# A change to a kernel

A Trainium2 kernel in raw Bass. Each change is traced through the code before it is run; then its result is given, and at the end why.

## The inputs

From the reference program:

~~~python
kernel_name = 'mk_sandwich_d1_jaxref_r8_9cdc19'
_drawn_inputs = setup_inputs
def setup_inputs(seed: int=0):
    np.random.seed(seed)
    _w = jnp.asarray
    def _L0_attn_setup():
        import jax, jax.numpy as jnp
        import numpy as np
        EPS = 1e-08
        def rms_norm(x, scale):
            d = x.shape[-1]
            norm = jnp.linalg.norm(x, ord=2, axis=-1, keepdims=True)
            rms = norm * d ** (-0.5)
            return scale * (x / (rms + EPS))
        key = jax.random.key(seed)
        ks = jax.random.split(key, 4)
        B, N, C, H = (2, 256, 128, 16)
        hd = C // H
        x = jax.random.normal(ks[0], (B, N, C), dtype=jnp.float32)
        Wqkv = jax.random.normal(ks[1], (C, 3 * C), dtype=jnp.float32) * C ** (-0.5)
        Wproj = jax.random.normal(ks[2], (C, C), dtype=jnp.float32) * C ** (-0.5)
        bproj = jnp.zeros((C,), dtype=jnp.float32)
        q_scale = jnp.ones((hd,), dtype=jnp.float32)
        k_scale = jnp.ones((hd,), dtype=jnp.float32)
        return {'x': x, 'Wqkv': Wqkv, 'Wproj': Wproj, 'bproj': bproj, 'q_scale': q_scale, 'k_scale': k_scale}
    _L0_attn_in = _L0_attn_setup()
    def _L0_ffn_setup():
        import jax, jax.numpy as jnp
        import numpy as np
        E, K = (8, 2)
        DM, DE = (128, 352)
        B, S = (1, 256)
        EPS = 1e-06
        def _rmsnorm(x, w):
            var = jnp.mean(jnp.square(x), axis=-1, keepdims=True)
            return x * jax.lax.rsqrt(var + EPS) * w
        key = jax.random.key(seed)
        kx, kg, k1, k2, k3 = jax.random.split(key, 5)
        def kaiming_uniform(k, shape, fan_in):
            bound = 1.0 / np.sqrt(fan_in)
            return jax.random.uniform(k, shape, jnp.float32, -bound, bound)
        return {'x': jax.random.normal(kx, (B, S, DM), jnp.float32), 'gate_w': kaiming_uniform(kg, (E, DM), DM), 'rms_w': jnp.ones((DM,), jnp.float32), 'W1': kaiming_uniform(k1, (E, DE, DM), DE * DM), 'W2': kaiming_uniform(k2, (E, DE, DM), DE * DM), 'W3': kaiming_uniform(k3, (E, DM, DE), DM * DE)}
    _L0_ffn_in = _L0_ffn_setup()
    _d = {'L0_attn_x': _L0_attn_in['x'], 'L0_attn_Wqkv': _L0_attn_in['Wqkv'], 'L0_attn_Wproj': _L0_attn_in['Wproj'], 'L0_attn_bproj': _L0_attn_in['bproj'], 'L0_attn_q_scale': _L0_attn_in['q_scale'], 'L0_attn_k_scale': _L0_attn_in['k_scale'], 'L0_ffn_gate_w': _L0_ffn_in['gate_w'], 'L0_ffn_rms_w': _L0_ffn_in['rms_w'], 'L0_ffn_W1': _L0_ffn_in['W1'], 'L0_ffn_W2': _L0_ffn_in['W2'], 'L0_ffn_W3': _L0_ffn_in['W3']}
    _x0 = _d['L0_attn_x']
    _d['L0_attn_x'] = jax.random.normal(jax.random.fold_in(jax.random.key(seed), 1), (4, 512, 128), dtype=_x0.dtype)
    del _x0
    return _d
def setup_inputs(seed=0):
    import zlib
    import numpy as np
    out = dict(_drawn_inputs(seed))
    spreads = {'L0_attn_bproj': (0.0, 0.1),
     'L0_attn_q_scale': (1.0, 0.2),
     'L0_attn_k_scale': (1.0, 0.2),
     'L0_ffn_rms_w': (1.0, 0.6)}
    factors = {'L0_ffn_gate_w': 47.621, 'L0_ffn_W1': 44.297, 'L0_ffn_W2': 43.579, 'L0_ffn_W3': 43.438}
    for name, (base, spread) in spreads.items():
        noise = np.random.default_rng([zlib.crc32(name.encode()), seed]).standard_normal(out[name].shape)
        drawn = base * np.exp(spread * noise) if base else spread * noise
        out[name] = jnp.asarray(drawn.astype(out[name].dtype))
    for name, factor in factors.items():
        out[name] = (out[name] * factor).astype(out[name].dtype)
    return out
~~~

## The kernel

This version passes the check below. Parts that the changes do not touch are left out, as marked.

~~~python
import concourse.bass as bass
from concourse import mybir
from contextlib import ExitStack
F32 = mybir.dt.float32
F16 = mybir.dt.float16
U32 = mybir.dt.uint32
ALU = mybir.AluOpType
ACT = mybir.ActivationFunctionType
AX = mybir.AxisListType
P = 128
B, N, C = 4, 512, 128
T = N // P
H, HD = 16, 8
G = H // 4
E, DE = 8, 352
PARTS = [(0, 128), (128, 128), (256, 96)]
TILES = E * len(PARTS)
UNITS = G * T
# ... lines 19 to 37 stand in the diff
        return self.base + self.names.index(name)
class Steps:
    def __init__(self, eng, sem, b, per):
        self.eng, self.sem, self.b, self.per, self.n = eng, sem, b, per, 0
    def do(self, instruction):
        self.n += 1
        assert self.n <= self.per
        instruction.then_inc(self.sem, 1)
    def wait(self):
        self.eng.wait_ge(self.sem, self.b * self.per + self.n)
def layers(nc, x, wqkv, wproj, bproj, q_scale, k_scale, gate_wT, rms_w, w1T, w2T, w3T, out):
    with ExitStack() as ctx:
        def sb(name, shape, dt=F32):
            return ctx.enter_context(nc.sbuf_tensor(name, shape, dt))
        def sem(name):
            return ctx.enter_context(nc.semaphore(name))
        stream = sb("stream", [P, B * T, C])
        wqkv_sb = sb("wqkv_sb", [P, 3 * C])
# ... lines 56 to 60 left out
        qks = sb("qks", [P, H * HD])
        w_raw = sb("w_raw", [P, 2, E * DE])
        w_hi = sb("w_hi", [P, 2, E * DE], F16)
        w_lo = sb("w_lo", [P, 2, E * DE], F16)
        w3 = sb("w3", [P, E, 3, C])
        gw = sb("gw", [P, E])
        gw_hi = sb("gw_hi", [P, E], F16)
        gw_lo = sb("gw_lo", [P, E], F16)
        ident = sb("ident", [P, P])
        ident16 = sb("ident16", [P, P], F16)
        expert_no = sb("expert_no", [P, E])
        half = sb("half", [P, T * 2 * H])
        neg_half = sb("neg_half", [P, T])
        qks_neg = sb("qks_neg", [P, H * HD])
        qks_max = sb("qks_max", [P, 1])
# ... lines 76 to 81 stand in the diff
        var_eps = sb("var_eps", [P, T])
        rstd = sb("rstd", [P, T])
        xn = sb("xn", [P, T, C])
        xnT = sb("xnT", [P, N])
        qkv = sb("qkv", [P, T, 3 * C])
        squares = sb("squares", [P, T, 2 * C])
# ... lines 88 to 92 left out
        qn = sb("qn", [P, T * H, HD])
        kn = sb("kn", [P, T, H * HD])
        kw = sb("kw", [P, T * H, HD])
        stack = sb("stack", [P, 2, T * H, 2, 2, HD], F16)
        qkT = sb("qkT", [P, 2 * G, N], F16)
        v_ext = sb("v_ext", [P, T * H, 32])
        PR = 8
        probs = sb("probs", [P, PR, N])
        oT = sb("oT", [P, N])
        recip = sb("recip", [P, T, 4])
        attn = sb("attn", [P, T, C])
        attnT = sb("attnT", [P, N])
        z = sb("z", [P, T, C])
        zn = sb("zn", [P, T, C])
        p_stats = sb("p_stats", [P, T, 6])
        p_moments = sb("p_moments", [P, T, 2])
        p_var = sb("p_var", [P, T])
# ... lines 110 to 116 stand in the diff
        logit = sb("logit", [P, T, E])
        top = sb("top", [P, T, E])
        top_at = sb("top_at", [P, T, E], U32)
        top_no = sb("top_no", [P, T, 2])
        gap = sb("gap", [P, T])
        e2 = sb("e2", [P, T])
        e_sum = sb("e_sum", [P, T])
        e_inv = sb("e_inv", [P, T])
        w_top = sb("w_top", [P, 2, T])
        w_a = sb("w_a", [P, T, E])
        w_b = sb("w_b", [P, T, E])
        route = sb("route", [P, B, T * E])
        route_now = sb("route_now", [P, T * E])
        th = sb("th", [P, 2, N])
        act2 = sb("act2", [P, 2, N])
        HR = 3
        hid = sb("hid", [P, HR, N])
        acc = sb("acc", [P, T, C])
        f_stats = sb("f_stats", [P, T, 6])
        f_moments = sb("f_moments", [P, T, 2])
        f_var = sb("f_var", [P, T])
        f_rstd = sb("f_rstd", [P, T])
# ... lines 139 to 148 stand in the diff
            sem(n) for n in ("ident_zero", "ident", "ident16", "constants", "v_zero"))
        s_c = sem("constant_steps")
        s_split = sem("weights_split")
        s_full, s_free = sem("misc_full"), sem("misc_free")
# ... lines 153 to 163 stand in the diff
        s_route_now = sem("route_now")
# ... lines 165 to 170 stand in the diff
            return ap[:, bass.ds(b * T + t, 1), :].rearrange("p a c -> p (a c)")
        def batch_of(ap, b):
            if isinstance(b, int):
                return ap[:, b, :]
            return ap[:, bass.ds(b, 1), :].rearrange("p a n -> p (a n)")
        def some(b):
            return not isinstance(b, int) or b > 0
        def iterations(eng, run):
            run(None, None, 0)
            run(0, None, 1)
            with eng.Fori(1, B - 1) as b:
                run(b, b - 1, b + 1)
            run(B - 1, B - 2, None)
            run(None, B - 1, None)
        @block.sync
# ... lines 186 to 192 stand in the diff
            sp.dma_start(wproj_sb[:, :], wproj).then_inc(s_attn_w, 16)
            sp.dma_start(bproj_sb[:, :], bproj).then_inc(s_attn_w, 16)
            sp.dma_start(rms_sb[:, :], rms_w).then_inc(s_attn_w, 16)
            sp.dma_start(gw[:, :], gate_wT).then_inc(s_ffn_w, 16)
            sp.dma_start(w_raw[:, 0, :], w1T).then_inc(s_ffn_w, 16)
            sp.dma_start(w_raw[:, 1, :], w2T).then_inc(s_ffn_w, 16)
            for i, (first, rows_i) in enumerate(PARTS):
                sp.dma_start(w3[0:rows_i, :, i, :],
                             w3T[:, first:first + rows_i, :].rearrange("e p m -> p e m")).then_inc(s_w3, 16)
            def store(b):
                sp.wait_ge(s_result, b + 1)
                dst = out[b] if isinstance(b, int) else out[bass.ds(b, 1)].rearrange("a n c -> (a n) c")
                sp.dma_start(dst.rearrange("(t p) c -> p t c", p=P), result[:, :, :]).then_inc(s_out, 16)
            def run(att, ffn, prep):
# ... lines 207 to 218 stand in the diff
            pool.iota(expert_no[:, :], [[1, E]], base=0, channel_multiplier=0,
                      allow_small_or_imprecise_dtypes=True).then_inc(s_const, 1)
            pool.memset(v_ext[:, :, :], 0.0).then_inc(s_vzero, 1)
# ... lines 222 to 228 stand in the diff
            def run(att, ffn, prep):
                if prep is not None:
                    norm_power(prep, s_var, s_rstd, var_eps, rstd, 0, 1)
                    pool.wait_ge(s_msq, prep + 1)
                    pool.tensor_tensor(rms[:, :], msq[:, :], half[:, :], ALU.pow).then_inc(s_rms, 1)
                    if some(prep):
                        pool.wait_ge(s_pv, prep * UNITS)
                    pool.wait_ge(s_free, Uses(att, True)["qkv3"] + 1)
                    pool.tensor_tensor(held_pool[:, :], half[:, 0:1], half[:, 0:1], ALU.mult)
                    for t in range(T):
                        ins = pool.tensor_copy(v_ext[:, t * H:(t + 1) * H, 0:HD],
# ... lines 240 to 257 stand in the diff
                for t in range(T):
# ... lines 259 to 264 stand in the diff
                    ins = transposes(misc, lambda t: xn[:, t, :], ident)
                elif name.startswith("qkv"):
                    t = int(name[3:])
                    fill(uses, name)
                    ins = pe.matmul(misc[:, 0:3 * C], xnT[:, t * P:(t + 1) * P], wqkv_sb[:, :],
                                    start=True, stop=True)
                elif name.startswith("stack"):
                    t = int(name[5:])
                    pe.wait_ge(s_stack, prep + 1)
                    fill(uses, name)
                    for qk in range(2):
                        for g in range(G):
                            at = (qk * G + g) * P
                            src = stack[:, qk, t * H + 4 * g:t * H + 4 * g + 4, :, :, :]
                            ins = pe.transpose(misc16[:, at:at + P],
                                               src.rearrange("p h a b c -> p (h a b c)"), ident16[:, :])
                elif name.startswith("oT"):
                    g = int(name[2:])
                    pe.wait_ge(s_o, att * G + g + 1)
                    fill(uses, name)
                    ins = transposes(misc, lambda t: oT[:, t * P:(t + 1) * P], ident)
                elif name == "aT":
                    fill(uses, name)
                    pe.wait_ge(s_free, uses["oT3"] + 1)
                    ins = transposes(misc, lambda t: attn[:, t, :], ident)
                elif name == "proj":
                    fill(uses, name)
                    pe.wait_ge(s_free, uses["aT"] + 1)
                    for t in range(T):
                        ins = pe.matmul(misc[:, t * C:(t + 1) * C], attnT[:, t * P:(t + 1) * P],
                                        wproj_sb[:, :], start=True, stop=True)
                elif name == "yT":
                    pe.wait_ge(s_y, att + 1)
                    fill(uses, name)
                    for s in range(2):
                        for t in range(T):
                            at = s * N + t * P
                            ins = pe.transpose(misc16[:, at:at + P], y_split[:, s, t, :], ident16[:, :])
                elif name == "logits":
                    fill(uses, name)
                    now = batch_of(yT, att)
                    for t in range(T):
                        for i, (s, w) in enumerate(((0, gw_hi), (0, gw_lo), (1, gw_hi), (1, gw_lo))):
                            at = s * N + t * P
                            ins = pe.matmul(misc[:, t * E:(t + 1) * E], yT_static(at), w[:, :],
                                            start=i == 0, stop=i == 3)
# ... lines 311 to 326 stand in the diff
                pe.wait_ge(s_exp, b * 4 * UNITS + 4 * u + 4)
                if u == 0:
                    pe.wait_ge(s_v, b + 1)
                if m == 0 and (g > 0 or some(b)):
                    pe.wait_ge(s_o, b * G + g)
                for j in range(4):
                    ins = pe.matmul(o_bank[32 * j:32 * j + 32, :], v_ext[:, m * H + 4 * g + j, :],
# ... lines 334 to 357 stand in the diff
            def run(att, ffn, prep):
                nonlocal y_now
                if att is None and ffn is None:
                    uses = Uses(None, True)
                    for name in PREP_USES:
# ... lines 363 to 368 stand in the diff
                    y_now = batch_of(yT, att)
                if ffn is not None:
# ... lines 371 to 406 stand in the diff
                    if name == "qkv0" and some(prep):
                        act.wait_ge(s_v, prep)
                    t = int(name[3:])
                    copy_out(uses, name, qkv[:, t, :], misc[:, 0:3 * C])
                elif name.startswith("stack"):
                    t = int(name[5:])
                    copy_out(uses, name, qkT[:, :, t * P:(t + 1) * P],
                             misc16.rearrange("p (a n) -> p a n", n=P))
                elif name == "aT":
# ... lines 416 to 422 stand in the diff
                    if u >= 2:
# ... lines 424 to 452 stand in the diff
                                misc_use(name, uses, att, prep)
                        if s == SLOTS - 1:
                            act.wait_ge(s_gap, att + 1)
                            act.activation(e2[:, :], gap[:, :], ACT.Exp).then_inc(s_e2, 1)
            iterations(act, run)
# ... lines 458 to 463 stand in the diff
                                        op0=ALU.mult, op1=ALU.mult))
            c.wait()
            c.do(v.tensor_scalar(qks_neg[:, :], qks[:, :], -1.0, None, ALU.mult))
            c.wait()
            c.do(v.tensor_tensor(squares[:, 0, 0:P], qks[:, :], qks_neg[:, :], ALU.max))
            c.wait()
            c.do(v.reduce_max(qks_max[:, :], squares[:, 0, 0:P], AX.X))
            c.wait()
            c.do(v.tensor_scalar(shift0[:, :], qks_max[:, :], -float(HD), SAFE, ALU.mult, ALU.add))
            c.wait()
# ... lines 474 to 480 stand in the diff
                    c.do(v.tensor_copy(gw_hi[:, :], gw[:, :]))
                    c.wait()
                    c.do(v.tensor_tensor(gw_lo[:, :], gw[:, :], gw_hi[:, :], ALU.subtract))
# ... lines 484 to 486 left out
            def moments_of(st, src, s_mom, mom, var, ready):
                for t in range(T):
                    st.do(v.bn_stats(s_mom[:, t, :], src(t)))
                st.wait()
                st.do(v.tensor_copy(held_dve[:, :], half[:, 0:1]))
                for t in range(T):
                    st.do(v.bn_aggr(mom[:, t, :], s_mom[:, t, :]))
                st.wait()
                v.tensor_scalar(var[:, :], mom[:, :, 1], LN_EPS, None, ALU.add).then_inc(ready, 1)
# ... lines 496 to 499 left out
            def prep_ln(b):
                st = Steps(dve, s_prep, b, PREP_STEPS)
                dve.wait_ge(s_x if some(b) else s_x0, 16)
                moments_of(st, lambda t: tile_of(stream, b, t), stats, moments, var_eps, s_var)
                return st
            def prep_xn(b, st):
                dve.wait_ge(s_rstd, b + 1)
                for t in range(T):
                    ins = v.tensor_scalar(xn[:, t, :], tile_of(stream, b, t), moments[:, t, 0:1],
# ... lines 509 to 511 left out
                st.wait()
                ins.then_inc(s_xn, 1)
            def prep_squares(b, st, uses):
                dve.wait_ge(s_free, uses["qkv3"] + 1)
                st.do(v.tensor_tensor(squares[:, :, :], qkv[:, :, 0:2 * C], qkv[:, :, 0:2 * C], ALU.mult))
                st.wait()
                st.do(v.reduce_sum(ssq[:, :], squares[:, :, :].rearrange("p t (h c) -> p (t h) c", c=HD), AX.X))
                st.wait()
                v.tensor_scalar(msq[:, :], ssq[:, :], 1.0 / HD, None, ALU.mult).then_inc(s_msq, 1)
            def prep_norm(b, st):
                dve.wait_ge(s_rms, b + 1)
                st.do(v.tensor_scalar(rms_eps[:, :], rms[:, :], QK_EPS, None, ALU.add))
                st.wait()
                st.do(v.reciprocal(inv[:, :], rms_eps[:, :]))
                st.wait()
                by_head = inv[:, :].rearrange("p (t h a) -> p t h a", t=T, a=1)
                for dst, first, h0 in ((qn[:, :, :].rearrange("p (t h) c -> p t h c", t=T), 0, 0),
                                       (kn[:, :, :].rearrange("p t (h c) -> p t h c", c=HD), C, H)):
# ... lines 530 to 556 stand in the diff
                v.reciprocal(recip[:, :, :], view[:, :, :, HD]).then_inc(s_attn, 1)
                dve.wait_ge(s_attn, b * G + g + 1)
                v.tensor_tensor(attn[:, :, 32 * g:32 * g + 32].rearrange("p t (j c) -> p t j c", c=HD),
# ... lines 560 to 566 stand in the diff
                v.tensor_tensor(z[:, :, :], misc[:, :].rearrange("p (t c) -> p t c", t=T),
                                spread(bproj_sb[:, :].rearrange("p (a c) -> p a c", a=1), 1, T),
                                ALU.add).then_inc(s_free, 1)
                dve.wait_ge(s_free, uses["proj"] + 1)
                moments_of(st, lambda t: z[:, t, :], p_stats, p_moments, p_var, s_pvar)
                return st
            def post_x1(b, st):
                dve.wait_ge(s_prstd, 3 * b + 1)
                normalised(st, lambda t: zn[:, t, :], lambda t: z[:, t, :], p_moments, p_rstd)
                st.wait()
                for t in range(T):
                    st.do(v.tensor_tensor(x1[:, t, :], tile_of(stream, b, t), zn[:, t, :], ALU.add))
                st.wait()
                moments_of(st, lambda t: x1[:, t, :], p_stats, p_moments, p_var, s_pvar)
            def post_xin(b, st):
                dve.wait_ge(s_prstd, 3 * b + 2)
# ... lines 583 to 598 stand in the diff
                st.wait()
                v.tensor_tensor(y_split[:, 1, :, :], y[:, :, :], y_split[:, 0, :, :],
                                ALU.subtract).then_inc(s_y, 1)
            def post_top(b, st, uses):
                dve.wait_ge(s_full, uses["logits"] + 1)
                v.tensor_copy(logit[:, :, :], misc[:, 0:T * E].rearrange("p (t e) -> p t e", t=T)
                              ).then_inc(s_free, 1)
                dve.wait_ge(s_free, uses["logits"] + 1)
                st.do(v.tensor_copy(held_dve[:, :], half[:, 0:1]))
                for t in range(T):
                    st.do(v.max(top[:, t, :], logit[:, t, :]))
                st.wait()
                v.tensor_tensor(gap[:, :], top[:, :, 1], top[:, :, 0], ALU.subtract).then_inc(s_gap, 1)
                for t in range(T):
                    st.do(v.max_index(top_at[:, t, :], top[:, t, :], logit[:, t, :]))
                st.wait()
                st.do(v.tensor_copy(top_no[:, :, :], top_at[:, :, 0:2]))
            def post_route(b, st):
                dve.wait_ge(s_e2, b + 1)
                st.do(v.tensor_scalar(e_sum[:, :], e2[:, :], 1.0, None, ALU.add))
                st.wait()
                st.do(v.reciprocal(e_inv[:, :], e_sum[:, :]))
                st.wait()
                st.do(v.tensor_scalar(w_top[:, 0, :], e_inv[:, :], 0.5, None, ALU.mult))
                st.wait()
                st.do(v.tensor_tensor(w_top[:, 1, :], w_top[:, 0, :], e2[:, :], ALU.mult))
                st.wait()
                for n, dst in enumerate((w_a, w_b)):
                    for t in range(T):
                        st.do(v.tensor_scalar(dst[:, t, :], expert_no[:, :], top_no[:, t, n:n + 1],
                                              w_top[:, n, t:t + 1], ALU.is_equal, ALU.mult))
                st.wait()
                st.do(v.tensor_tensor(batch_of(route, b), w_a[:, :, :].rearrange("p t e -> p (t e)"),
# ... lines 632 to 676 stand in the diff
            def run(att, ffn, prep):
                if att is None and ffn is None:
                    st = prep_ln(prep)
# ... lines 680 to 726 stand in the diff
           L0_ffn_gate_w, L0_ffn_rms_w, L0_ffn_W1, L0_ffn_W2, L0_ffn_W3):
    import numpy as np
    import concourse.bacc as bacc
    from concourse.bass_utils import run_bass_kernel_spmd
    def rows(a, repeat=1):
        return np.ascontiguousarray(np.broadcast_to(np.tile(np.asarray(a), repeat), (P, a.shape[0] * repeat)))
    arrays = {
        "x": np.ascontiguousarray(L0_attn_x),
        "wqkv": np.ascontiguousarray(L0_attn_Wqkv),
        "wproj": np.ascontiguousarray(L0_attn_Wproj),
        "bproj": rows(L0_attn_bproj),
        "q_scale": rows(L0_attn_q_scale, H),
        "k_scale": rows(L0_attn_k_scale, H),
# ... lines 740 to 752 left out
~~~

## The check

Each version is built for the chip and then run in the instruction-level simulator with its race detector on. The run must end, and the outputs must be finite and agree with the reference within bounds. A version can fail by a data race, a semaphore race, a deadlock, NaN or inf, wrong values, a read of memory that it has not written, or a refusal by the build. The simulator fills memory that was never written with NaN and refuses most reads of bytes that still belong to an earlier tile. The race detector takes semaphore waits and drains, with what follows from them, as order. Queue order serves between TensorE's matmuls and transposes, except in the row-tile case below; on another engine it does not order a compute instruction's write after an earlier compute instruction's read, whatever the distance. It also counts as data races, when nothing orders them, two engines on one PSUM bank and 32-partition quadrant, reads included; two matmuls from different row tiles of one tiling mode into one bank and quadrant; and two Pool instructions in which different Q7 cores both read or both write the same 16 partitions, the cores being counted from each operand's start partition. A wait on an engine's compute instruction covers its earlier compute instructions. Most reads of SBUF or PSUM bytes last written under another tensor's name are refused, padding included.

## Change 1, to the kernel above

~~~diff
--- before.py
+++ after.py
@@ -19,19 +19,25 @@
 SLOTS = TILES
 SAFE = 80.0
 LN_EPS, QK_EPS, FFN_EPS = 1e-5, 1e-8, 1e-6
-MISC = {2: ["xT"], 3: ["qkv0"], 4: ["qkv1"], 5: ["oT0", "qkv2"], 6: ["qkv3"], 9: ["oT1"], 13: ["oT2"],
+MISC = {1: ["xT"], 2: ["qkv0"], 3: ["qkv1"], 4: ["qkv2"], 5: ["oT0", "qkv3"], 9: ["oT1"], 13: ["oT2"],
         16: ["stack0"], 17: ["oT3", "stack1"], 18: ["aT", "stack2"], 19: ["proj", "stack3"],
         22: ["yT"], 23: ["logits"]}
+PREP_LN, PREP_XN, PREP_SQUARES, PREP_NORM, PREP_LOW = 0, 1, 6, 12, 14
+POST_Z, POST_X1, POST_XIN, POST_Y, POST_TOP = 19, 20, 21, 22, 23
 PREP_USES = ["xT", "qkv0", "qkv1", "qkv2", "qkv3", "stack0", "stack1", "stack2", "stack3"]
 ALL_USES = [name for slot in sorted(MISC) for name in MISC[slot]]
 POST_USES = [name for name in ALL_USES if name not in PREP_USES]
 N_PREP, N_ALL = len(PREP_USES), len(ALL_USES)
+CREDIT = 3
+def upto(n):
+    return n + CREDIT
 def spread(ap, axis, n):
     shape = list(ap.shape)
     shape[axis] = n
     return ap.broadcast_to(shape)
 class Uses:
     def __init__(self, b, prep):
+        self.alone = b is None
         self.base = 0 if b is None else b * N_ALL + N_PREP
         self.names = PREP_USES if b is None else ALL_USES if prep else POST_USES
     def __getitem__(self, name):
@@ -76,6 +82,7 @@
         shift0 = sb("shift0", [P, 1])
         shift = sb("shift", [P, 1])
         held_dve = sb("held_dve", [P, 1])
+        warm = sb("warm", [P, 1])
         held_pool = sb("held_pool", [P, 1])
         stats = sb("stats", [P, T, 6])
         moments = sb("moments", [P, T, 2])
@@ -110,7 +117,9 @@
         p_rstd = sb("p_rstd", [P, T])
         x1 = sb("x1", [P, T, C])
         xin = sb("xin", [P, T, C])
-        xin_sq = sb("xin_sq", [P, T, C])
+        xin_ms = sb("xin_ms", [P, 3, T])
+        y_rstd = sb("y_rstd", [P, T])
+        ffn_eps = sb("ffn_eps", [P, T])
         y = sb("y", [P, T, C])
         y_split = sb("y_split", [P, 2, T, C], F16)
         yT = sb("yT", [P, B, 2 * N], F16)
@@ -139,10 +148,15 @@
         fn = sb("fn", [P, T, C])
         result = sb("result", [P, T, C])
         bank = [ctx.enter_context(nc.psum_tensor(f"bank{i}", [P, N], F32)) for i in range(8)]
-        SR = 3
-        score = bank[0:SR]
-        o_bank, up, gate, down, misc = bank[3:8]
-        misc16 = misc[:, :].bitcast(F16)
+        o_bank, misc = bank[2], bank[7]
+        def score_banks(ffn):
+            return bank[0:2] if ffn is not None else bank[0:2] + bank[3:5]
+        up_banks = bank[3:5]
+        def gate_banks(att):
+            return bank[5:6] if att is not None else [bank[5], bank[0]]
+        def down_banks(att):
+            return bank[6:7] if att is not None else [bank[6], bank[1]]
+        s_wqkv = sem("wqkv_in")
         s_x0, s_x, s_small, s_attn_w, s_ffn_w, s_w3 = (
             sem(n) for n in ("x0_in", "x_in", "small_in", "attn_w_in", "ffn_w_in", "w3_in"))
         s_id0, s_ident, s_ident16, s_const, s_vzero = (
@@ -153,11 +167,13 @@
         s_prep = sem("prep_steps")
         s_var, s_rstd = sem("prep_var"), sem("prep_rstd")
         s_xn, s_msq, s_rms = sem("xn_ready"), sem("msq_ready"), sem("rms_ready")
+        s_qkn, s_high = sem("qk_normed"), sem("high_parts")
         s_stack, s_v = sem("stack_ready"), sem("v_ready")
         s_qk, s_exp, s_pv, s_o, s_attn = (
             sem(n) for n in ("scores_done", "probs_done", "pv_done", "o_copied", "attn_steps"))
         s_post, s_pvar, s_prstd, s_y = (
             sem(n) for n in ("post_steps", "post_var", "post_rstd", "y_ready"))
+        s_ms = sem("mean_square_steps")
         s_gap, s_e2 = sem("gap_ready"), sem("e2_ready")
         s_up, s_gate, s_tanh, s_act, s_hid, s_dn, s_comb = (
             sem(n) for n in ("up_done", "gate_done", "tanh_done", "act_done", "hid_done", "down_done", "combined"))
@@ -165,6 +181,10 @@
         s_fin, s_fvar, s_frstd, s_result, s_out = (
             sem(n) for n in ("final_steps", "final_var", "final_rstd", "result_ready", "out_written"))
         block = ctx.enter_context(nc.Block())
+        def misc_bank(name, att):
+            if att is None and name != "xT":
+                return bank[int(name[-1]) + (4 if name.startswith("stack") else 0)]
+            return misc
         def tile_of(ap, b, t):
             if isinstance(b, int):
                 return ap[:, b * T + t, :]
@@ -186,7 +206,7 @@
         def _(sp):
             rows = x.rearrange("b (t p) c -> p (b t) c", p=P)
             sp.dma_start(stream[:, 0:T, :], rows[:, 0:T, :]).then_inc(s_x0, 16)
-            sp.dma_start(wqkv_sb[:, :], wqkv).then_inc(s_attn_w, 16)
+            sp.dma_start(wqkv_sb[:, :], wqkv).then_inc(s_wqkv, 16)
             sp.dma_start(qs_sb[:, :], q_scale).then_inc(s_small, 16)
             sp.dma_start(ks_sb[:, :], k_scale).then_inc(s_small, 16)
             sp.dma_start(stream[:, T:B * T, :], rows[:, T:B * T, :]).then_inc(s_x, 16)
@@ -207,12 +227,13 @@
                 if ffn is not None:
                     store(ffn)
             iterations(sp, run)
-            sp.wait_ge(s_out, 16 * B)
+            sp.wait_ge(s_out, upto(16 * B))
         @block.gpsimd
         def _(pool):
             pool.memset(ident[:, :], 0.0).then_inc(s_id0, 1)
             pool.memset(neg_half[:, :], -0.5).then_inc(s_const, 1)
             pool.memset(half[:, :], 0.5).then_inc(s_const, 1)
+            pool.memset(ffn_eps[:, :], FFN_EPS).then_inc(s_const, 1)
             pool.wait_ge(s_id0, 1)
             pool.affine_select(out=ident[:, :], in_=ident[:, :], compare_op=ALU.not_equal, fill=1.0,
                                base=0, pattern=[[-1, P]], channel_multiplier=1).then_inc(s_ident, 1)
@@ -222,7 +243,7 @@
             pool.wait_ge(s_vzero, 1)
             pool.memset(v_ext[:, :, HD:HD + 1], 1.0).then_inc(s_vzero, 1)
             pool.wait_ge(s_vzero, 2)
-            pool.wait_ge(s_const, 3)
+            pool.wait_ge(s_const, 4)
             def norm_power(b, ready, done, src, dst, n, of):
                 pool.wait_ge(ready, b * of + n + 1)
                 pool.tensor_tensor(dst[:, :], src[:, :], neg_half[:, :], ALU.pow).then_inc(done, 1)
@@ -240,18 +261,29 @@
                                                qkv[:, t, 2 * C:3 * C].rearrange("p (h c) -> p h c", c=HD))
                     ins.then_inc(s_v, 1)
                 if att is not None:
-                    for n in range(3):
-                        norm_power(att, s_pvar, s_prstd, p_var, p_rstd, n, 3)
+                    for n in range(2):
+                        norm_power(att, s_pvar, s_prstd, p_var, p_rstd, n, 2)
+                    st = Steps(pool, s_ms, att, 3)
+                    pool.wait_ge(s_prstd, att * 3 + 2)
+                    st.do(pool.tensor_tensor(xin_ms[:, 0, :], p_rstd[:, :], p_rstd[:, :], ALU.mult))
+                    st.wait()
+                    st.do(pool.tensor_tensor(xin_ms[:, 1, :], xin_ms[:, 0, :], p_moments[:, :, 1], ALU.mult))
+                    st.wait()
+                    st.do(pool.tensor_tensor(xin_ms[:, 2, :], xin_ms[:, 1, :], ffn_eps[:, :], ALU.add))
+                    st.wait()
+                    pool.tensor_tensor(y_rstd[:, :], xin_ms[:, 2, :], neg_half[:, :], ALU.pow).then_inc(s_prstd, 1)
                 if ffn is not None:
                     norm_power(ffn, s_fvar, s_frstd, f_var, f_rstd, 0, 1)
             iterations(pool, run)
         @block.tensor
         def _(pe):
             pe.wait_ge(s_ident, 1)
-            pe.wait_ge(s_attn_w, 64)
+            pe.wait_ge(s_wqkv, 16)
             pe.wait_ge(s_ident16, 1)
             def fill(uses, name):
                 n = uses[name]
+                if uses.alone:
+                    n = min(n, 1)
                 if not isinstance(n, int) or n > 0:
                     pe.wait_ge(s_free, n)
             def transposes(dst, src, what):
@@ -259,6 +291,8 @@
                     ins = pe.transpose(dst[:, t * P:(t + 1) * P], src(t), what[:, :])
                 return ins
             def misc_use(name, uses, att, prep):
+                misc = misc_bank(name, att)
+                misc16 = misc[:, :].bitcast(F16)
                 if name == "xT":
                     pe.wait_ge(s_xn, prep + 1)
                     fill(uses, name)
@@ -311,16 +345,16 @@
                 ins.then_inc(s_full, 1)
             def yT_static(at):
                 return y_now[:, at:at + P]
-            def scores(b, u, pair):
+            def scores(b, u, pair, banks):
                 g, m = divmod(u, T)
                 for j in (2 * pair, 2 * pair + 1):
                     n = 4 * u + j
-                    if n >= SR:
-                        pe.wait_ge(s_exp, b * 4 * UNITS + n - SR + 1)
+                    if n >= len(banks):
+                        pe.wait_ge(s_exp, b * 4 * UNITS + n - len(banks) + 1)
                     elif some(b):
                         pe.wait_ge(s_exp, b * 4 * UNITS)
                     r = slice(32 * j, 32 * j + 32)
-                    pe.matmul(score[n % SR][:, :], qkT[r, G + g, m * P:(m + 1) * P], qkT[r, g, :],
+                    pe.matmul(banks[n % len(banks)][:, :], qkT[r, G + g, m * P:(m + 1) * P], qkT[r, g, :],
                               start=True, stop=True).then_inc(s_qk, 1)
             def weighted(b, u):
                 g, m = divmod(u, T)
@@ -334,24 +368,23 @@
                                     probs[:, (4 * u + j) % PR, :], start=m == 0, stop=m == T - 1,
                                     skip_group_check=True)
                 ins.then_inc(s_pv, 1)
-            def expand(b, k, which, y_b):
+            def expand(b, k, which, y_b, banks):
                 e, i = divmod(k, len(PARTS))
                 at, rows = e * DE + PARTS[i][0], PARTS[i][1]
-                dst, done, used = ((up, s_up, s_act), (gate, s_gate, s_hid))[which]
-                if k > 0 or some(b):
-                    pe.wait_ge(used, b * TILES + k)
+                dst, done, used = banks[k % len(banks)], (s_up, s_gate)[which], (s_act, s_hid)[which]
+                pe.wait_ge(used, upto(b * TILES + k + 1 - len(banks)))
                 hi, lo = (w[:, which, at:at + rows] for w in (w_hi, w_lo))
                 pe.matmul(dst[0:rows, :], hi, y_b[:, 0:N], start=True, stop=False)
                 pe.matmul(dst[0:rows, :], hi, y_b[:, N:2 * N], start=False, stop=False)
                 pe.matmul(dst[0:rows, :], lo, y_b[:, 0:N], start=False, stop=True).then_inc(done, 1)
-            def contract(b, k):
+            def contract(b, k, banks):
                 e, i = divmod(k, len(PARTS))
                 rows = PARTS[i][1]
-                pe.wait_ge(s_hid, b * TILES + k + 1)
-                if i == 0 and (e > 0 or some(b)):
-                    pe.wait_ge(s_comb, b * E + e)
-                for t in range(T):
-                    ins = pe.matmul(down[:, t * C:(t + 1) * C], hid[0:rows, k % HR, t * P:(t + 1) * P],
+                pe.wait_ge(s_hid, upto(b * TILES + k + 1))
+                if i == 0:
+                    pe.wait_ge(s_comb, upto(b * E + e + 1 - len(banks)))
+                for t in range(T):
+                    ins = pe.matmul(banks[e % len(banks)][:, t * C:(t + 1) * C], hid[0:rows, k % HR, t * P:(t + 1) * P],
                                     w3[0:rows, e, i, :], start=i == 0 and t == 0,
                                     stop=i == len(PARTS) - 1, skip_group_check=True)
                 ins.then_inc(s_dn, 1)
@@ -363,6 +396,7 @@
                         misc_use(name, uses, None, prep)
                     return
                 uses = Uses(att, prep is not None) if att is not None else None
+                s_banks, g_banks, d_banks = score_banks(ffn), gate_banks(att), down_banks(att)
                 if att is not None:
                     before = Uses(att - 1, True) if some(att) else Uses(None, True)
                     pe.wait_ge(s_free, before["stack3"] + 1)
@@ -371,36 +405,42 @@
                     y_ffn = batch_of(yT, ffn)
                     if att is None:
                         pe.wait_ge(s_free, Uses(ffn, False)["yT"] + 1)
+                        pe.wait_ge(s_exp, B * 4 * UNITS)
                 for s in range(SLOTS):
                     if att is not None and s < UNITS:
-                        scores(att, s, 0)
+                        scores(att, s, 0, s_banks)
                     if ffn is not None:
-                        expand(ffn, s, 0, y_ffn)
-                        expand(ffn, s, 1, y_ffn)
+                        expand(ffn, s, 0, y_ffn, up_banks)
+                        expand(ffn, s, 1, y_ffn, g_banks)
                     if att is not None and s < UNITS:
-                        scores(att, s, 1)
+                        scores(att, s, 1, s_banks)
                     if att is not None and 1 <= s <= UNITS:
                         weighted(att, s - 1)
                     if ffn is not None and s >= 1:
-                        contract(ffn, s - 1)
+                        contract(ffn, s - 1, d_banks)
                     if att is not None:
                         if ffn is None and s == UNITS + 1:
+                            pe.wait_ge(s_attn_w, 48)
                             pe.wait_ge(s_split, 4)
                             pe.wait_ge(s_w3, 48)
                         for name in MISC.get(s, ()):
                             if name in uses.names:
                                 misc_use(name, uses, att, prep)
                 if ffn is not None:
-                    contract(ffn, SLOTS - 1)
+                    contract(ffn, SLOTS - 1, d_banks)
             y_now = None
             iterations(pe, run)
         @block.scalar
         def _(act):
+            act.wait_ge(s_const, 4)
+            act.activation(warm[:, :], half[:, 0:1], ACT.Exp)
             act.wait_ge(s_c, 6)
             def copy_out(uses, name, dst, src):
                 act.wait_ge(s_full, uses[name] + 1)
                 act.activation(dst, src, ACT.Copy).then_inc(s_free, 1)
             def misc_use(name, uses, att, prep):
+                misc = misc_bank(name, att)
+                misc16 = misc[:, :].bitcast(F16)
                 if name == "xT":
                     copy_out(uses, name, xnT[:, :], misc[:, :])
                 elif name.startswith("qkv"):
@@ -416,7 +456,18 @@
                     copy_out(uses, name, attnT[:, :], misc[:, :])
                 elif name == "yT":
                     copy_out(uses, name, batch_of(yT, att), misc16)
-            def exps(b, u, pair):
+            def high_parts(b):
+                act.wait_ge(s_qkn, b + 1)
+                for dst, src in ((stack[:, 0, :, 0, :, :], qn), (stack[:, 1, :, :, 0, :], kw)):
+                    ins = act.activation(dst, spread(src[:, :, :].rearrange("p n (a c) -> p n a c", a=1), 2, 2),
+                                         ACT.Copy)
+                ins.then_inc(s_high, 1)
+            def o_copy(b, g, uses):
+                act.wait_ge(s_pv, b * UNITS + (g + 1) * T)
+                if g > 0:
+                    act.wait_ge(s_full, uses[f"oT{g - 1}"] + 1)
+                act.activation(oT[:, :], o_bank[:, :], ACT.Copy).then_inc(s_o, 1)
+            def exps(b, u, pair, banks):
                 for j in (2 * pair, 2 * pair + 1):
                     n = 4 * u + j
                     act.wait_ge(s_qk, b * 4 * UNITS + n + 1)
@@ -424,29 +475,33 @@
                         act.wait_ge(s_pv, b * UNITS + u - 1)
                     elif some(b):
                         act.wait_ge(s_pv, b * UNITS)
-                    act.activation(probs[:, n % PR, :], score[n % SR][:, :], ACT.Exp,
+                    act.activation(probs[:, n % PR, :], banks[n % len(banks)][:, :], ACT.Exp,
                                    bias=shift[:, :]).then_inc(s_exp, 1)
             def tanh(b, k):
                 rows = PARTS[k % len(PARTS)][1]
                 act.wait_ge(s_up, b * TILES + k + 1)
-                if k >= 2:
-                    act.wait_ge(s_act, b * TILES + k - 1)
-                elif some(b):
-                    act.wait_ge(s_act, b * TILES)
-                act.activation(th[0:rows, k % 2, :], up[0:rows, :], ACT.Tanh, scale=0.5).then_inc(s_tanh, 1)
+                act.wait_ge(s_act, upto(b * TILES + k - 1))
+                act.activation(th[0:rows, k % 2, :], up_banks[k % 2][0:rows, :], ACT.Tanh, scale=0.5).then_inc(s_tanh, 1)
             def run(att, ffn, prep):
                 if att is None and ffn is None:
                     for name in PREP_USES:
+                        if name == "stack0":
+                            high_parts(prep)
                         misc_use(name, Uses(None, True), None, prep)
                     return
                 uses = Uses(att, prep is not None) if att is not None else None
+                s_banks = score_banks(ffn)
                 for s in range(SLOTS):
                     if att is not None and s < UNITS:
-                        exps(att, s, 0)
+                        exps(att, s, 0, s_banks)
                     if ffn is not None:
                         tanh(ffn, s)
                     if att is not None and s < UNITS:
-                        exps(att, s, 1)
+                        exps(att, s, 1, s_banks)
+                    if prep is not None and s == PREP_NORM + 1:
+                        high_parts(prep)
+                    if att is not None and s >= 4 and s % T == 0 and s // T <= G:
+                        o_copy(att, s // T - 1, uses)
                     if att is not None:
                         for name in MISC.get(s, ()):
                             if name in uses.names:
@@ -458,6 +513,8 @@
         @block.vector
         def _(dve):
             v = dve
+            for start in (s_act, s_hid, s_dn, s_comb, s_out):
+                dve.sem_inc(start, CREDIT)
             c = Steps(dve, s_c, 0, 100)
             dve.wait_ge(s_small, 32)
             c.do(v.scalar_tensor_tensor(out=qks[:, :], in0=qs_sb[:, :], scalar=HD ** -0.5, in1=ks_sb[:, :],
@@ -474,7 +531,7 @@
             c.do(v.tensor_scalar(shift[:, :], shift0[:, :], 0.0, None, ALU.min))
             dve.wait_ge(s_ident, 1)
             v.tensor_copy(ident16[:, :], ident[:, :]).then_inc(s_ident16, 1)
-            dve.wait_ge(s_const, 3)
+            dve.wait_ge(s_const, 4)
             def split_weights(n):
                 if n == 0:
                     dve.wait_ge(s_ffn_w, 48)
@@ -530,27 +587,19 @@
                     st.do(v.tensor_tensor(dst, qkv[:, :, first:first + C].rearrange("p t (h c) -> p t h c", c=HD),
                                           spread(by_head[:, :, h0:h0 + H, :], 3, HD), ALU.mult))
                 st.wait()
-                st.do(v.tensor_tensor(kw[:, :, :].rearrange("p (t h) c -> p t (h c)", t=T), kn[:, :, :],
-                                      spread(qks[:, :].rearrange("p (a n) -> p a n", a=1), 1, T), ALU.mult))
-            def prep_stack(b, st):
-                st.wait()
+                v.tensor_tensor(kw[:, :, :].rearrange("p (t h) c -> p t (h c)", t=T), kn[:, :, :],
+                                spread(qks[:, :].rearrange("p (a n) -> p a n", a=1), 1, T),
+                                ALU.mult).then_inc(s_qkn, 1)
+            def prep_low(b, st):
+                dve.wait_ge(s_high, b + 1)
                 q2 = spread(qn[:, :, :].rearrange("p n (a c) -> p n a c", a=1), 2, 2)
                 k2 = spread(kw[:, :, :].rearrange("p n (a c) -> p n a c", a=1), 2, 2)
                 q_hi, q_lo = stack[:, 0, :, 0, :, :], stack[:, 0, :, 1, :, :]
                 k_hi, k_lo = stack[:, 1, :, :, 0, :], stack[:, 1, :, :, 1, :]
-                st.do(v.tensor_copy(q_hi, q2))
-                st.do(v.tensor_copy(k_hi, k2))
-                st.wait()
                 st.do(v.tensor_tensor(q_lo, q2, q_hi, ALU.subtract))
-                st.wait()
                 v.tensor_tensor(k_lo, k2, k_hi, ALU.subtract).then_inc(s_stack, 1)
                 assert st.n == PREP_STEPS, st.n
-            PREP_STEPS = 9 + 3 + 2 + 2 + 2 + 1 + 3
-            def o_copy(b, g, uses):
-                dve.wait_ge(s_pv, b * UNITS + (g + 1) * T)
-                if g > 0:
-                    dve.wait_ge(s_full, uses[f"oT{g - 1}"] + 1)
-                v.tensor_copy(oT[:, :], o_bank[:, :]).then_inc(s_o, 1)
+            PREP_STEPS = 9 + 3 + 2 + 2 + 2 + 1
             def o_norm(b, g, uses):
                 dve.wait_ge(s_full, uses[f"oT{g}"] + 1)
                 view = misc[:, :].rearrange("p (t j c) -> p t j c", t=T, c=32)
@@ -560,7 +609,7 @@
                                 view[:, :, :, 0:HD],
                                 spread(recip[:, :, :].rearrange("p t (j a) -> p t j a", a=1), 3, HD),
                                 ALU.mult).then_inc(s_free, 1)
-            POST_STEPS = 3 + (2 * 2 + 2 + 2) * T + 2 + (T + 1) + (2 * T + 1) + (4 + 2 * T + 1)
+            POST_STEPS = 3 + (2 * 2 + 2 + 2) * T + (T + 1) + (2 * T + 1) + (4 + 2 * T + 1)
             def post_z(b, uses):
                 st = Steps(dve, s_post, b, POST_STEPS)
                 dve.wait_ge(s_full, uses["proj"] + 1)
@@ -583,16 +632,11 @@
                 normalised(st, lambda t: xin[:, t, :], lambda t: x1[:, t, :], p_moments, p_rstd)
                 for t in range(T):
                     st.do(v.tensor_copy(tile_of(stream, b, t), x1[:, t, :]))
-                st.wait()
-                st.do(v.tensor_tensor(xin_sq[:, :, :], xin[:, :, :], xin[:, :, :], ALU.mult))
-                st.wait()
-                st.do(v.reduce_sum(e_sum[:, :], xin_sq[:, :, :], AX.X))
-                st.wait()
-                v.tensor_scalar(p_var[:, :], e_sum[:, :], 1.0 / C, FFN_EPS, ALU.mult, ALU.add).then_inc(s_pvar, 1)
             def post_y(b, st):
                 dve.wait_ge(s_prstd, 3 * b + 3)
-                for t in range(T):
-                    st.do(v.scalar_tensor_tensor(out=y[:, t, :], in0=xin[:, t, :], scalar=p_rstd[:, t:t + 1],
+                st.wait()
+                for t in range(T):
+                    st.do(v.scalar_tensor_tensor(out=y[:, t, :], in0=xin[:, t, :], scalar=y_rstd[:, t:t + 1],
                                                  in1=rms_sb[:, :], op0=ALU.mult, op1=ALU.mult))
                 st.wait()
                 st.do(v.tensor_copy(y_split[:, 0, :, :], y[:, :, :]))
@@ -632,45 +676,40 @@
                                       w_b[:, :, :].rearrange("p t e -> p (t e)"), ALU.add))
                 assert st.n == POST_STEPS, st.n
                 st.wait()
-            def hidden(b, k):
+            def hidden(b, k, banks):
                 rows = PARTS[k % len(PARTS)][1]
                 dve.wait_ge(s_tanh, b * TILES + k + 1)
-                if k >= 2:
-                    dve.wait_ge(s_hid, b * TILES + k - 1)
-                elif some(b):
-                    dve.wait_ge(s_hid, b * TILES)
+                dve.wait_ge(s_hid, upto(b * TILES + k - 1))
                 v.scalar_tensor_tensor(out=act2[0:rows, k % 2, :], in0=th[0:rows, k % 2, :], scalar=1.0,
-                                       in1=up[0:rows, :], op0=ALU.add, op1=ALU.mult).then_inc(s_act, 1)
-                dve.wait_ge(s_act, b * TILES + k + 1)
+                                       in1=up_banks[k % 2][0:rows, :], op0=ALU.add,
+                                       op1=ALU.mult).then_inc(s_act, 1)
+                dve.wait_ge(s_act, upto(b * TILES + k + 1))
                 dve.wait_ge(s_gate, b * TILES + k + 1)
-                if k >= HR:
-                    dve.wait_ge(s_dn, b * TILES + k - HR + 1)
-                elif some(b):
-                    dve.wait_ge(s_dn, b * TILES)
-                v.tensor_tensor(hid[0:rows, k % HR, :], act2[0:rows, k % 2, :], gate[0:rows, :],
-                                ALU.mult).then_inc(s_hid, 1)
-            def combine(b, e):
-                dve.wait_ge(s_dn, b * TILES + (e + 1) * len(PARTS))
+                dve.wait_ge(s_dn, upto(b * TILES + k + 1 - HR))
+                v.tensor_tensor(hid[0:rows, k % HR, :], act2[0:rows, k % 2, :],
+                                banks[k % len(banks)][0:rows, :], ALU.mult).then_inc(s_hid, 1)
+            def combine(b, e, banks):
+                dve.wait_ge(s_dn, upto(b * TILES + (e + 1) * len(PARTS)))
                 if e == 0:
                     dve.wait_ge(s_route_now, b + 1)
                 else:
-                    dve.wait_ge(s_comb, b * E + e)
+                    dve.wait_ge(s_comb, upto(b * E + e))
                 for t in range(T):
                     before = xin if e == 0 else acc
-                    ins = v.scalar_tensor_tensor(out=acc[:, t, :], in0=down[:, t * C:(t + 1) * C],
+                    ins = v.scalar_tensor_tensor(out=acc[:, t, :],
+                                                 in0=banks[e % len(banks)][:, t * C:(t + 1) * C],
                                                  scalar=route_now[:, t * E + e:t * E + e + 1],
                                                  in1=before[:, t, :], op0=ALU.mult, op1=ALU.add)
                 ins.then_inc(s_comb, 1)
             FIN_STEPS = 9 + 4
             def final(b):
-                dve.wait_ge(s_comb, (b + 1) * E)
+                dve.wait_ge(s_comb, upto((b + 1) * E))
                 st = Steps(dve, s_fin, b, FIN_STEPS)
                 moments_of(st, lambda t: acc[:, t, :], f_stats, f_moments, f_var, s_fvar)
                 dve.wait_ge(s_frstd, b + 1)
                 normalised(st, lambda t: fn[:, t, :], lambda t: acc[:, t, :], f_moments, f_rstd)
                 st.wait()
-                if some(b):
-                    dve.wait_ge(s_out, 16 * b)
+                dve.wait_ge(s_out, upto(16 * b))
                 for t in range(T):
                     ins = v.tensor_tensor(result[:, t, :], fn[:, t, :], tile_of(stream, b, t), ALU.add)
                 ins.then_inc(s_result, 1)
@@ -680,47 +719,46 @@
                     prep_xn(prep, st)
                     prep_squares(prep, st, Uses(None, True))
                     prep_norm(prep, st)
-                    prep_stack(prep, st)
+                    prep_low(prep, st)
                     return
                 uses = Uses(att, prep is not None) if att is not None else None
                 if ffn is not None:
                     v.tensor_copy(route_now[:, :], batch_of(route, ffn)).then_inc(s_route_now, 1)
+                g_banks, d_banks = gate_banks(att), down_banks(att)
                 for s in range(SLOTS):
+                    if ffn is not None and s >= 4 and (s - 4) % len(PARTS) == 0:
+                        combine(ffn, (s - 4) // len(PARTS), d_banks)
                     if prep is not None:
-                        if s == 0:
+                        if s == PREP_LN:
                             st_prep = prep_ln(prep)
-                        elif s == 1:
+                        elif s == PREP_XN:
                             prep_xn(prep, st_prep)
-                        elif s == 7:
+                        elif s == PREP_SQUARES:
                             prep_squares(prep, st_prep, uses)
-                        elif s == 14:
+                        elif s == PREP_NORM:
                             prep_norm(prep, st_prep)
-                        elif s == 15:
-                            prep_stack(prep, st_prep)
+                        elif s == PREP_LOW:
+                            prep_low(prep, st_prep)
                     if ffn is not None:
-                        hidden(ffn, s)
-                        if s >= 4 and (s - 4) % len(PARTS) == 0:
-                            combine(ffn, (s - 4) // len(PARTS))
-                    elif att is not None and s in (3, 6):
+                        hidden(ffn, s, g_banks)
+                    elif s in (3, 6):
                         split_weights((s - 3) // 3)
                     if att is not None:
-                        if s >= 4 and s % T == 0 and s // T <= G:
-                            o_copy(att, s // T - 1, uses)
                         if s >= 5 and s % T == 1 and s // T <= G:
                             o_norm(att, s // T - 1, uses)
-                        if s == 19:
+                        if s == POST_Z:
                             st_post = post_z(att, uses)
-                        elif s == 20:
+                        elif s == POST_X1:
                             post_x1(att, st_post)
-                        elif s == 21:
+                        elif s == POST_XIN:
                             post_xin(att, st_post)
-                        elif s == 22:
+                        elif s == POST_Y:
                             post_y(att, st_post)
-                        elif s == 23:
+                        elif s == POST_TOP:
                             post_top(att, st_post, uses)
                             post_route(att, st_post)
                 if ffn is not None:
-                    combine(ffn, E - 1)
+                    combine(ffn, E - 1, d_banks)
                     final(ffn)
             iterations(dve, run)
 def kernel(L0_attn_x, L0_attn_Wqkv, L0_attn_Wproj, L0_attn_bproj, L0_attn_q_scale, L0_attn_k_scale,
~~~

### Trace

**Step 1. The hunks in order.**
- `MISC` moves xT and qkv one slot earlier; slot constants; `CREDIT = 3`, `upto`; `Uses.alone`.
- `warm`, `xin_ms`, `y_rstd`, `ffn_eps` added; `xin_sq` removed.
- Banks: scores 0,1 (plus 3,4 without ffn), `o_bank` 2, up 3,4, gate 5 (plus 0), down 6 (plus 1), `misc` 7.
- New semaphores `s_wqkv`, `s_qkn`, `s_high`, `s_ms`.
- `misc_bank`: the opening prep uses banks 0–3 (qkv) and 4–7 (stack).
- SP: `wqkv` on `s_wqkv`; final wait `upto(16 * B)`.
- Pool: `ffn_eps` memset, `s_const` 4, `norm_power(..., n, 2)`, `xin_ms` chain to `y_rstd`.
- PE: `fill` capped when alone, bank lists, credited waits, `s_attn_w` 48, `s_exp` wait.
- ACT: `warm`, `high_parts`, `o_copy` moved here, `tanh` on `up_banks`.
- DVE: `sem_inc(start, CREDIT)` on `s_act, s_hid, s_dn, s_comb, s_out`; `prep_low`; step counts; `combine` moved ahead of `hidden`.

**Step 2. Step counts.** `prep_norm` loses one `st.do` and `prep_stack` goes from 3 to 1, so 22 − 3 = 19 = `9 + 3 + 2 + 2 + 2 + 1`. `post_xin` loses two `st.do`, and `POST_STEPS` loses `+ 2`. `s_pvar` now rises twice per batch, matching `of = 2`; `s_prstd` still rises three times. The counts agree.

**Step 3. Banks in `run(None, None, 0)`.** xT fills bank 7. Every later use waits `s_free >= 1`, which is ACT's copy of xT. That frees bank 7 for stack3 and orders `xnT`. stack0..3 wait `s_stack >= 1` and use banks 4..7, each copied after its own `s_full`. In `run(0, None, 1)` PE first waits `before["stack3"] + 1 = 9`, so all nine copies end before scores reach banks 0,1,3,4. No bank is shared unordered.

**Step 4. Banks across runs.** Scores n=0..3 of batch 0 take four fresh banks, and n=4 waits `s_exp >= 1`. Does `expand(0, 0, 0)` overwrite bank 3 under an Exp? `weighted(0, 15)` waited `s_exp >= 64` earlier on PE, which closes it. Up tile k=5 (bank 4) waits `s_act >= upto(4) = 7`, the DVE read of tile 3, which itself followed `s_tanh`. ACT and DVE on one up bank are ordered by `s_tanh`. In the last run gate uses bank 0 and down bank 1 after `pe.wait_ge(s_exp, B * 4 * UNITS)` = 256. `contract` e=1 waits `s_comb >= upto(24)`, and e=2 (bank 6) waits `upto(25)`, the first combine. These close.

**Step 5. `o_copy` on ACT.** At s=4, g=0 it waits `s_pv >= 4`, from `weighted(att, 3)` in PE slot 4. That needs `s_exp` for unit 3, issued in ACT slot 3. PE's `contract(ffn, 3)` needs DVE's `hidden(3)`, from the previous slot. No cycle forms. For g=0 of the next batch, the old `oT3` read precedes aT on PE, and ACT waited on aT's `s_full`.

**Step 6. Misc order and `stack`.** The order is xT(1), qkv0..2, oT0 and qkv3 (5). `prep_squares` at s=6 waits qkv3's copy, which needs `o_norm(0)` at DVE s=5, already issued. `high_parts` at ACT s=13 waits `s_qkn` from DVE s=12, and `prep_low` at s=14 waits `s_high`. Its overwrite of `stack` follows ACT's earlier waits on `s_full` for the previous stack uses. `qn` and `kw` are rewritten only after `s_high` was waited. `q_lo` and `k_lo` are disjoint halves, so the dropped `st.wait()` guarded nothing between them. The Copy writes F16 into SBUF, which is legal for ACT.

**Step 7. Pool chain.** `p_rstd` is read after `wait_ge(s_prstd, att * 3 + 2)`, and `p_moments` after `s_pvar >= 2b + 2`. The next `bn_aggr` into `p_moments` comes after `post_y` waited `3b + 3`. `y_rstd` is read after that same wait. Its next write follows `s_pvar` of batch b+1, a later DVE instruction. All operands start at partition 0. In value, mean(xin²) = var·rstd², as coded, if `normalised` is a plain normalisation; its lines are left out. `ffn_eps` is covered by `s_const >= 4` (three memsets and the iota).

**Step 8. `warm` and `s_attn_w`.** `warm` reads `half` after `s_const >= 4` and nothing else touches it. `s_attn_w` now totals 48, and PE waits for it at s=17 of batch 0, before proj at s=19. The printed DVE lines hold no wait on it.

**Step 9. Credit on compute semaphores.** With b=0, k=0: `tanh` waits `s_act >= upto(-1) = 2` and `expand` waits the same value; `hidden` waits `s_hid >= 2` and `s_dn >= upto(-2) = 1`; `contract` waits `s_comb >= 3`. Each is met by the credit alone. The values 1 and 2 lie inside the single +3 jump. Can another increment meet them? The first real `s_act`, `s_hid` and `s_comb` increments are DVE's own, and they depend on work gated by these waits. The first PE `s_dn` increment follows `s_hid >= 4`, which needs the credit. So the sums are unambiguous. How the detector treats a wait value that is jumped over, the Trainium skill does not say.

**Step 10. Credit on `s_out`.** This semaphore is a DMA completion semaphore: `dma_start(dst..., result).then_inc(s_out, 16)`. DVE now raises it to 3 with `sem_inc` before any store. The first `store(0)` follows `s_result >= 1`, so it is issued with `s_out` = 3. The waits become 3, 19, 35, 51 on DVE and 67 on SP. The Trainium skill, "DMA: Bandwidth & Descriptors", states that a DMA's semaphore is dedicated to it, must be 0 at its first DMA use, and is waited on at multiples of 16. The printed lines break all three points: a compute queue increments it, it starts at 3, and 19 is no multiple of 16. Arithmetically 19 still means all 16 increments of store 0 have landed, because only one store is in flight (store 1 needs `s_result >= 2`, after that wait). So `result` itself stays protected, and the fault lies in the semaphore's use. SP's only link to the credit runs through `s_result`, a later instruction on the same DVE queue. `sem_inc` is a sequencer instruction placed ahead of it.

**Step 11. `combine` moved first.** At s=4 it waits `s_dn >= upto(3)`, from `contract(ffn, 2)` in PE slot 3, which needs `hidden(2)`. It reads `xin` long before `post_xin` at s=21, with `s_comb` waits between. `contract(3)` in slot 4 waits `s_comb >= upto(1)`, which this combine gives. No cycle.

**Step 12. Weighing.** The banks, step counts and wait chains close on printed lines, and no data race, deadlock or value error was found. Two places remain. The `s_out` credit departs from a stated rule on every schedule, at the first store and at the waits for 19 and above. The waits at 1 and 2 inside the credit jump come earlier in the run, but they are only a possible complaint. Both concern semaphores. A refusal at build time over the `s_out` misuse is the next candidate. A pass remains plausible, since the riskiest access, the rewrite of `result`, is arithmetically closed by `dve.wait_ge(s_out, upto(16 * b))`. The forecast is a semaphore race on the credited semaphores.

Verdict before the run: it fails with a semaphore race (chance of passing: 42 in 100).

### Result

The version passed the check.

## Why change 1 passed

A near version failed with a data race:

~~~text
RaceCondition: Single-core race (core 0)
READ(xin) without proper synchronization with prior op WRITE(xin) which is DVE instruction #99, but this READ is only synchronized with DVE instructions through #98.
Prior Instruction I-3818 : DVE TensorScalarPtr wait:S[post_rstd]>=2 out=[dt.float32@xin_set:[[512, 128], [1, 128]]] in=[dt.float32@x1_set:[[512, 128], [1, 128]], dt.float32@p_moments_set:[[8, 128], [1, 1]], dt.float32@p_rstd_set:[[4, 128], [1, 1]]] op0=AluOpType.subtract reverse0=False op1=AluOpType.mult reverse1=False apply_transpose=False is_tensor_scalar_addr=False is_scalar_tensor_tensor=False is_tensor_tensor_scan=False negate_second_output=False  update:S[post_steps]++1
[cut]
~~~

From that version to this one:

~~~diff
--- before.py
+++ after.py
@@ -635,4 +635,5 @@
             def post_y(b, st):
                 dve.wait_ge(s_prstd, 3 * b + 3)
+                st.wait()
                 for t in range(T):
                     st.do(v.scalar_tensor_tensor(out=y[:, t, :], in0=xin[:, t, :], scalar=y_rstd[:, t:t + 1],
~~~

The weakest place is `xin`. The change deletes the `st.wait()` and the `xin_sq` chain from `post_xin`. Before it, that wait and `s_pvar` put the third `s_prstd` increment behind the writes of `xin`. Now Pool's `xin_ms` chain gives that increment from `p_rstd` and `p_moments` alone, so `wait_ge(s_prstd, 3 * b + 3)` covers DVE only through `post_x1`. The added `st.wait()` in `post_y` waits on `s_post` for all of `post_xin`.

The near version lacks that line. Its message names I-3818: wait `post_rstd>=2` (b = 0), output `xin`, inputs `x1`, `p_moments`, `p_rstd`. That is the first `normalised` write, DVE #99, with the read ordered only through #98. The read is cut from the message; of the two printed reads of `xin`, the one in `combine` follows `dve.wait_ge(s_route_now, b + 1)` on a later DVE instruction, which leaves the `scalar_tensor_tensor` with `in0=xin[:, t, :]` in `post_y`.

The deciding rule comes from the message: a DVE read of a DVE write needs a wait or an explicit drain that covers the write. The Trainium skill, "VectorE: DVE Perf Modes", agrees that such a read can be stale, but measured that one intervening DVE op removes this. Four `tensor_copy` instructions intervene here, so page and message disagree on this pair. The chip was not run.

The credited `s_out` stands in the passing version. Each store follows the previous wait through `s_result`, so 19, 35, 51 and 67 each mean whole stores.

The trace in hindsight. Step 10 found that "Arithmetically 19 still means all 16 increments of store 0 have landed", yet step 12 ranked the `s_out` credit as a fault because it "departs from a stated rule on every schedule". It assumed that the detector enforces the DMA page's advice (zero at first use, multiples of 16). Step 10's own conclusion that "the fault lies in the semaphore's use" rests on the same assumption, and the run did not bear it out. Steps 9 and 10 had shown no wait that different increments can meet and no unordered increment, with the credit issued ahead of `s_result`. The page gives its rule without a reason; whether the chip needs it for these stores is open, since the chip was not run.

No step visited the read of `xin` in `post_y`. Step 1 omitted the added `st.wait()`, step 2 counted the lost `st.do` calls but not the waits removed with them, and step 7 checked only `y_rstd` among the operands of `post_y`. Step 12 therefore named `result` as the riskiest access, where `xin` was. The recounted numbers (19 steps, 7, 24, 25, 64, 256) are right.

To carry over. When a statistic moves to another engine and is computed from other inputs, list what the old semaphore chain also ordered, and find a wait that still covers each same-engine read of those tiles.
